# A change to a kernel

A Trainium2 kernel in raw Bass. Each change is traced through the code before it is run; then its result is given, and at the end why.

## The inputs

From the reference program:

~~~python
kernel_name = 'mk_dlrm_tower_d1_rec_r8_5b49fd'
~~~

The reference program's inputs, by name, type and shape:

~~~text
dense_ctx: float32 [512, 16]
ids: int32 [512, 32]
tbl_0: float32 [12500, 64]
tbl_1: float32 [125000, 64]
tbl_2: float32 [1000, 64]
tbl_3: float32 [12500, 64]
tbl_4: float32 [125000, 64]
tbl_5: float32 [1250, 64]
tbl_6: float32 [12500, 64]
tbl_7: float32 [1250, 64]
tbl_8: float32 [12500, 64]
tbl_9: float32 [125000, 64]
tbl_10: float32 [1250, 64]
tbl_11: float32 [1000, 64]
tbl_12: float32 [1000, 64]
tbl_13: float32 [1000, 64]
tbl_14: float32 [12500, 64]
tbl_15: float32 [1000, 64]
tbl_16: float32 [1250, 64]
tbl_17: float32 [1250, 64]
tbl_18: float32 [12500, 64]
tbl_19: float32 [1250, 64]
tbl_20: float32 [12500, 64]
tbl_21: float32 [1000, 64]
tbl_22: float32 [1250, 64]
tbl_23: float32 [1250, 64]
tbl_24: float32 [12500, 64]
tbl_25: float32 [1000, 64]
tbl_26: float32 [1000, 64]
tbl_27: float32 [1000, 64]
tbl_28: float32 [1250, 64]
tbl_29: float32 [1000, 64]
tbl_30: float32 [1000, 64]
tbl_31: float32 [1000, 64]
W_top1: float32 [272, 512]
b_top1: float32 [512]
W_top2: float32 [512, 256]
b_top2: float32 [256]
W_top3: float32 [256, 1]
L0_rec_W0: float32 [128, 1024]
L0_rec_b0: float32 [128]
L0_rec_W1: float32 [128, 2048]
L0_rec_b1: float32 [128]
L0_rec_W2: float32 [128, 2048]
L0_rec_b2: float32 [128]
~~~

## The kernel

This version passes the check below.

~~~python
from contextlib import ExitStack
import concourse.bass as bass
from concourse import mybir
FP32 = mybir.dt.float32
INT32 = mybir.dt.int32
ALU = mybir.AluOpType
ACT = mybir.ActivationFunctionType
B, NF, K = 512, 32, 64
C = 64
P = 128
Q = 32
DENSE = 16
BANK = 512
GROUPS = B // P
TILES = 8
SMP = 2 * TILES
STEPS = B // SMP
PAIRS = STEPS // 2
QUARTERS = 4
FQ = NF // QUARTERS
HF = NF // 2
D_COLS, L_COLS = 160, 128
X_AT = D_COLS + L_COLS
HALF = X_AT + HF
PROD = X_AT
BLOCKS = PROD // Q
ROW = 40
SHIFT = (0, 12, 24, 16)
SLOTS = 2 * D_COLS
A_COLS = L_COLS + HF
NS = NF + 1
W_SEQUENCE = ("w1d",) * 4 + ("x0",) + ("w0t",) * 3 + ("w1h",) * 2 + ("x1",) + ("w0z",) * 4 + ("v",) + ("x2",) \
    + ("d",) + ("w2c",) * 4 + ("x3",)
W_BANKS = sum(w[0] != "x" for w in W_SEQUENCE)
NTH = [W_SEQUENCE[:k].count(w) for k, w in enumerate(W_SEQUENCE)]
NSMALL = 9
NLATE = 3
T_BY_ACT, T_BY_DVE = (0, 2, 4, 6, 7), (1, 3, 5)
NA, ND = len(T_BY_ACT), len(T_BY_DVE)
LOOKUP_PAIRS = (GROUPS - 1) * QUARTERS // 2
HALF_B = B // 2
def dlrm_tower(nc, dense_ctx, ids, tables, W_top1, b_top1, W_top2, b_top2, W_top3,
               W0, b0, W1, b1, W2, b2, y_out):
    ctx = ExitStack()
    with ctx:
        def sb(name, shape, dt=FP32):
            return ctx.enter_context(nc.sbuf_tensor(name, shape, dt))
        def ps(name, shape):
            return ctx.enter_context(nc.psum_tensor(name, shape, FP32))
        def sem(name):
            return ctx.enter_context(nc.semaphore(name))
        X_flat = sb("X", [P, B // 2 * NF])
        X_fields = X_flat[:, :].rearrange("p (t f) -> p t f", f=NF)
        X_halves = X_flat[:, :].rearrange("p (u f) -> p u f", f=HF)
        G1_all = X_flat[:, :].rearrange("p (n y s) -> p n y s", n=STEPS, s=SMP)
        prod = sb("prod", [P, 2 * SMP * HALF])
        by_tile = [prod[:, :].rearrange("p (e t v c) -> p e t v c", e=2, v=2, c=HALF)[:, e] for e in range(2)]
        by_half = [p.rearrange("p t v c -> p (t v) c") for p in by_tile]
        fields = sb("fields", [P, 2, TILES, NS])
        PT = sb("PT", [P, SMP * PROD])
        PT_blocks = PT[:, :].rearrange("p (t b r) -> p t b r", t=TILES, r=Q)
        T_flat = sb("T_sb", [P, SLOTS * SMP])
        T_slots = T_flat[:, :].rearrange("p (c s) -> p c s", s=SMP)
        G2_flat = sb("G2_sb", [P, HF * B])
        G2_sb = G2_flat[:, :].rearrange("p (y b) -> p y b", y=HF)
        G2_parts = sb("G2_parts", [P, 2, HF * SMP])
        E_q = sb("E_q", [P, FQ, K])
        H_sb = sb("H_sb", [P, 2 * BANK])
        H_T = sb("H_T", [P, TILES, C])
        W1d = sb("W1d", [P, NF, C])
        W1h = sb("W1h", [P, HF, C])
        W2c = sb("W2c", [P, HF, P])
        W0T = sb("W0T", [P, 2 * BLOCKS, C])
        W0z = sb("W0z", [P, NF, C])
        V_T = sb("V_T", [P, 4, P])
        kept = sb("kept", [P, STEPS, NS * 4])
        b1_all = sb("b1_all", [P, C])
        ident = sb("ident", [P, P])
        ids_0 = sb("ids_0", [P, NF], INT32)
        ids_g = sb("ids_g", [P, NF], INT32)
        Wt3 = sb("Wt3", [P, 2])
        dT = sb("dT", [DENSE, B])
        b0_col = sb("b0_col", [P, 1])
        zb = sb("zb", [P, 3])
        zb64 = sb("zb64", [P, 3])
        bt1 = sb("bt1", [P, 4])
        bt2 = sb("bt2", [P, 2])
        E_0 = G2_flat[:, 0:NF * K].rearrange("p (z k) -> p z k", z=NF)
        W1_raw = G2_flat[:, 2048:4096].rearrange("p (i z) -> p i z", z=NF)
        W2_raw = G2_flat[:, 4096:6144].rearrange("p (i z) -> p i z", z=NF)
        W0_raw = G2_flat[:, 6144:7168].rearrange("p (i z) -> p i z", z=NF)
        W2_b1 = T_flat[:, 0:2048].rearrange("p (i z) -> p i z", z=NF)
        W0_sym = T_flat[0:C, 2048:2048 + 2 * PROD]
        d_raw = T_flat[:, 2624:2624 + GROUPS * DENSE].rearrange("p (g d) -> p g d", g=GROUPS)
        V_raw = T_flat[:, 2752:2752 + NF]
        Wt1 = prod[:, 0:1024].rearrange("p (a n) -> p a n", a=2)
        Wt2 = prod[:, 1024:2048].rearrange("p (a n) -> p a n", a=4)
        Wt1d = prod[0:DENSE, 2048:2560]
        zA = T_flat[:, 0:512]
        zB = T_flat[:, 512:1024]
        h1 = T_flat[:, 1024:3072].rearrange("p (m b) -> p m b", m=4)
        h2 = T_flat[:, 3072:4096].rearrange("p (m b) -> p m b", m=2)
        y_sb = T_flat[0:1, 4096:4608]
        psT = ps("psT", [P, 4, BANK])
        psX = ps("psX", [P, 4, BANK])
        small_in, late_in = sem("small_in"), sem("late_in")
        b1_in = sem("b1_in")
        w0_in, w1_in, w2_in, d_in = sem("w0_in"), sem("w1_in"), sem("w2_in"), sem("d_in")
        zeroed = sem("zeroed")
        v_products, v_raw = sem("v_products"), sem("v_raw")
        ids0_in, idsg_in = sem("ids0_in"), sem("idsg_in")
        identity = sem("identity")
        w0_sym = sem("w0_sym")
        zb_ready = sem("zb_ready")
        w_tr, w_evac = sem("w_tr"), sem("w_evac")
        first_rows = [sem(f"first_rows{q}") for q in range(QUARTERS)]
        rows_in = sem("rows_in")
        lookups_begun = sem("lookups_begun")
        x_tr = sem("x_tr")
        x_evac = [sem(f"x_evac{k}") for k in range(2)]
        px_ready, pt_ready = sem("px_ready"), sem("pt_ready")
        h_ready, h_evac, h_tr, ht_ready = sem("h_ready"), sem("h_evac"), sem("h_tr"), sem("ht_ready")
        t_ready, t_free = sem("t_ready"), sem("t_free")
        t_by_act, t_by_dve, t_stored = sem("t_by_act"), sem("t_by_dve"), sem("t_stored")
        g0_ready, g0_evac = sem("g0_ready"), sem("g0_evac")
        g1_sent = sem("g1_sent")
        turns = sem("turns")
        g2_ready, g2_copied, g2_added = sem("g2_ready"), sem("g2_copied"), sem("g2_added")
        z0_ready, z1_ready, z2_ready = sem("z0_ready"), sem("z1_ready"), sem("z2_ready")
        za_evac, zb_evac = sem("za_evac"), sem("zb_evac")
        h1_ready, h1_evac = sem("h1_ready"), sem("h1_evac")
        h2_ready, h2_evac = sem("h2_ready"), sem("h2_evac")
        y_ready, y_evac, y_sent = sem("y_ready"), sem("y_evac"), sem("y_sent")
        block = ctx.enter_context(nc.Block())
        def x_copy(copy, odd, bank, first_tile, first_field):
            rows = psX[C * odd:C * odd + C, bank, :].rearrange("p (a h s) -> p h s a", h=2, s=C)
            to = X_fields[:, bass.ds(first_tile, C), bass.ds(first_field + odd, FQ // 2, step=2)]
            for h in range(2):
                last = copy(to[C * h:C * h + C], rows[:, h])
            last.then_inc(x_evac[odd], 1)
        T_BANKS = [psT[:, 2:4], psX[:, 0:2], psX[:, 2:4], psT[:, 0:2], psT[:, 2:4], psX[:, 0:2], psT[:, 0:2], psT[:, 2:4]]
        def t_copy(copy, t):
            return copy(T_slots[:, :, 2 * t:2 * t + 2], T_BANKS[t][:, :, 0:SLOTS].rearrange("p h c -> p c h"))
        @block.sync
        def _(sp):
            sp.dma_start(ids_0[:, :], ids[0:P, :]).then_inc(ids0_in, 16)
            sp.dma_start(W1_raw.rearrange("p i z -> p (i z)"), W1).then_inc(w1_in, 16)
            sp.dma_start(W0_raw.rearrange("p i z -> p (i z)"), W0).then_inc(w0_in, 16)
            sp.dma_start(W2_raw.rearrange("p i z -> p (i z)"), W2).then_inc(w2_in, 16)
            sp.dma_start(d_raw, dense_ctx.rearrange("(g p) d -> p g d", p=P)).then_inc(d_in, 16)
            sp.dma_start(b1_all[:, :], b1[0:C].unsqueeze(0).broadcast_to([P, C])).then_inc(b1_in, 16)
            sp.dma_start(b0_col[0:C, :], b0[0:C].unsqueeze(1)).then_inc(small_in, 16)
            for r in (slice(0, C), slice(C, P)):
                sp.dma_start(zb[r, 0:1], b0[C:P].unsqueeze(1)).then_inc(small_in, 16)
                sp.dma_start(zb[r, 1:2], b1[C:P].unsqueeze(1)).then_inc(small_in, 16)
            sp.dma_start(zb[:, 2:3], b2.unsqueeze(1)).then_inc(small_in, 16)
            sp.dma_start(Wt3[:, :], W_top3.rearrange("(a p) o -> p (a o)", p=P),
                         allow_slow_non_contiguous=True).then_inc(small_in, 16)
            sp.dma_start(bt1[:, :], b_top1.rearrange("(m p) -> p m", p=P),
                         allow_slow_non_contiguous=True).then_inc(small_in, 16)
            sp.dma_start(bt2[:, :], b_top2.rearrange("(m p) -> p m", p=P),
                         allow_slow_non_contiguous=True).then_inc(small_in, 16)
            sp.sem_inc(t_free, 1)
            def keep_g1(n):
                sp.wait_ge(t_stored, n + 1)
                for v in range(2):
                    first = SMP * (D_COLS * v + L_COLS)
                    sp.dma_start(X_flat[C * v:C * v + C, bass.ds(n * (HF * SMP), HF * SMP)],
                                 T_flat[0:C, first:first + HF * SMP]).then_inc(g1_sent, 16)
                sp.wait_ge(g1_sent, 32 * (n + 1))
                sp.sem_inc(t_free, 1)
            with sp.Fori(0, STEPS - 1) as n:
                keep_g1(n)
            sp.dma_start(Wt1, W_top1[0:2 * P, :].rearrange("(a p) n -> p a n", p=P)).then_inc(late_in, 16)
            sp.dma_start(Wt1d, W_top1[2 * P:2 * P + DENSE, :]).then_inc(late_in, 16)
            sp.dma_start(Wt2, W_top2.rearrange("(a p) n -> p a n", p=P)).then_inc(late_in, 16)
            keep_g1(STEPS - 1)
            sp.wait_ge(y_evac, 1)
            sp.dma_start(y_out.rearrange("b o -> o b"), y_sb).then_inc(y_sent, 16)
            sp.wait_ge(y_sent, 16)
        @block.gpsimd
        def _(pool):
            nc.gpsimd.memset(ident[:, :], 0.0).then_inc(identity, 1)
            pool.wait_ge(identity, 1)
            nc.gpsimd.affine_select(out=ident[:, :], in_=ident[:, :], compare_op=ALU.not_equal, fill=1.0,
                                    base=0, pattern=[[-1, P]], channel_multiplier=1).then_inc(identity, 1)
            pool.wait_ge(ids0_in, 16)
            for z in range(NF):
                nc.gpsimd.indirect_dma_start(
                    out=E_0[:, z, :], out_offset=None, in_=tables[z],
                    in_offset=bass.IndirectOffsetOnAxis(ap=ids_0[:, z:z + 1], axis=0),
                ).then_inc(first_rows[z // FQ], 16)
            def lookups(g, q):
                if q == 0:
                    pool.wait_ge(x_tr, QUARTERS * g)
                    pool.sem_inc(lookups_begun, 1)
                    pool.dma_start(ids_g[:, :], ids[bass.ds(g * P, P), :]).then_inc(idsg_in, 16)
                    pool.wait_ge(idsg_in, 16 * g)
                else:
                    pool.wait_ge(x_tr, QUARTERS * g + q)
                pool.sem_inc(lookups_begun, 1)
                for z in range(FQ * q, FQ * q + FQ):
                    nc.gpsimd.indirect_dma_start(
                        out=E_q[:, z - FQ * q, :], out_offset=None, in_=tables[z],
                        in_offset=bass.IndirectOffsetOnAxis(ap=ids_g[:, z:z + 1], axis=0),
                    ).then_inc(rows_in, 16)
            with pool.Fori(1, GROUPS) as g:
                for q in range(QUARTERS):
                    lookups(g, q)
        @block.tensor
        def _(pe):
            mm = nc.tensor.matmul
            def transposed_to(out, rows, first, eye):
                n = rows.shape[1]
                return mm(out[first:first + n], rows, eye, start=True, stop=True, tile_position=(0, first))
            def x_transposes(rows, bank):
                for a in range(FQ // 2):
                    last = nc.tensor.transpose(psX[:, bank, P * a:P * a + P],
                                               rows[:, 2 * a:2 * a + 2, :].rearrange("s f k -> s (f k)"),
                                               ident[:, :])
                last.then_inc(x_tr, 1)
            def weight_bank(what, k, bank):
                if what == "w1d":
                    for zz in range(8):
                        for part in range(2):
                            last = transposed_to(bank[:, C * zz:C * zz + C], W1_raw[:, 0:C, 8 * k + zz], C * part,
                                                 ident[:, 0:C])
                if what == "w1h":
                    for zz in range(8):
                        for part in range(2):
                            last = transposed_to(bank[:, C * zz:C * zz + C], W1_raw[:, 0:C, HF * part + 8 * k + zz],
                                                 C * part, ident[:, C:P])
                if what == "w0t":
                    for b in range(8 * k, min(8 * k + 8, 2 * BLOCKS)):
                        for q in range(4):
                            last = transposed_to(bank[:, C * (b % 8):C * (b % 8) + C],
                                                 W0_sym[:, Q * b:Q * b + Q], Q * q, ident[0:C, 0:C])
                if what == "w0z":
                    for yy in range(8):
                        for j in range(4):
                            last = transposed_to(bank[:, C * yy:C * yy + C], W0_raw[:, :, 8 * k + yy], Q * j,
                                                 ident[:, C:P])
                if what == "v":
                    for j in range(4):
                        last = transposed_to(bank[:, 0:P], V_raw, Q * j, ident[:, :])
                if what == "d":
                    for g in range(GROUPS):
                        last = nc.tensor.transpose(bank[0:DENSE, P * g:P * g + P], d_raw[:, g, :], ident[:, :])
                if what == "w2c":
                    for a in range(4):
                        for part in range(2):
                            last = transposed_to(bank[:, P * a:P * a + P], W2_raw[:, 0:C, HF * part + 4 * k + a],
                                                 C * part, ident[:, :])
                last.then_inc(w_tr, 1)
            pe.wait_ge(identity, 2)
            banks = 0
            for place, what in enumerate(W_SEQUENCE):
                if what[0] == "x":
                    q = int(what[1])
                    pe.wait_ge(first_rows[q], 16 * FQ)
                    x_transposes(E_0[:, FQ * q:FQ * q + FQ, :], q)
                    continue
                if banks >= 4:
                    pe.wait_ge(w_evac, banks - 3)
                needs, value = {"w1d": (w1_in, 16), "w1h": (w1_in, 16), "w0t": (w0_sym, 1), "w0z": (w0_in, 16),
                                "v": (v_raw, 1), "d": (d_in, 16), "w2c": (w2_in, 16)}[what]
                pe.wait_ge(needs, value)
                weight_bank(what, NTH[place], psT[:, banks % 4, :])
                banks += 1
            def h_matmuls(m):
                pe.wait_ge(pt_ready, m + 1)
                pe.sem_inc(turns, 1)
                for blk in range(BLOCKS):
                    for q in range(4):
                        r = slice(Q * q, Q * q + Q)
                        for v in range(2):
                            last = mm(psX[C * v:C * v + C, q, 0:TILES * Q], W0T[r, BLOCKS * v + blk, :],
                                      PT_blocks[r, :, BLOCKS * v + blk, :],
                                      start=(blk == 0), stop=(blk == BLOCKS - 1), tile_position=(Q * q, C * v))
                last.then_inc(h_ready, 1)
            def h_transposes(m):
                pe.wait_ge(h_evac, m + 1)
                for t in range(TILES):
                    at = P * (t % 4)
                    last = nc.tensor.transpose(psX[:, t // 4, at:at + P], H_sb[:, P * t:P * t + P], ident[:, :])
                last.then_inc(h_tr, 1)
            def g0_matmuls(m, e):
                for t in range(TILES):
                    for h in range(2):
                        x = fields[C * h:C * h + C, e, t, :]
                        j, q = t % 4, t // 4
                        last = mm(psX[Q * j:Q * j + Q, 2 + h, NS * q:NS * (q + 1)], x[:, 0:NF], x,
                                  start=True, stop=True, tile_position=(C * h, Q * j))
                last.then_inc(g0_ready, 1)
            def t_matmuls(n, e):
                for t in range(TILES):
                    if t == 2:
                        pe.wait_ge(g0_evac, n + 1)
                    if t == 3:
                        pe.wait_ge(g2_copied, n + 1)
                    if t == 4:
                        pe.wait_ge(t_by_act, NA * n + 1)
                    if t in (5, 6):
                        pe.wait_ge(t_by_dve, ND * n + t - 4)
                    if t == 7:
                        pe.wait_ge(t_by_act, NA * n + 3)
                    pe.sem_inc(turns, 1)
                    for h in range(2):
                        r = slice(C * h, C * h + C)
                        weights = H_T[r, t, :]
                        out = T_BANKS[t][:, h, 0:SLOTS]
                        mm(out[0:C].rearrange("p (v c) -> p v c", v=2)[:, :, 0:A_COLS], weights,
                           by_tile[e][r, t, :, D_COLS:D_COLS + A_COLS], start=True, stop=True,
                           tile_position=(C * h, 0))
                        last = mm(out[C:P], weights, by_tile[e][r, t, :, 0:D_COLS], start=True, stop=True,
                                  tile_position=(C * h, C))
                    last.then_inc(t_ready, 1)
            def g2_matmuls(n, first, last_k):
                if first == 0:
                    pe.wait_ge(t_by_act, NA * (n + 1))
                    pe.wait_ge(t_by_dve, ND * (n + 1))
                    pe.sem_inc(t_stored, 1)
                low, high = slice(0, C), slice(C, P)
                cross = T_slots[low, :, :].rearrange("p (v c) s -> p v c s", v=2)[:, :, 0:L_COLS, :]
                for k in range(first, last_k):
                    start, stop = k == 0, k == HF - 1
                    mm(psT[low, 0, 0:HF * SMP], W1d[low, HF + k, :],
                       cross.rearrange("p v (z y) s -> p v z y s", y=HF)[:, :, :, k, :],
                       start=start, stop=stop, tile_position=(0, 0))
                    row = D_COLS * (k // 8) + HF * (k % 8)
                    mm(psT[high, 0, 0:HF * SMP], W1d[low, k, :], T_flat[low, SMP * row:SMP * (row + HF)],
                       start=start, stop=stop, tile_position=(0, C))
                    a, i = k // 4, k % 4
                    for v in range(2):
                        out = psT[C * v:C * v + C, 1, 0:HF * SMP]
                        row = D_COLS * v + ROW * i + SHIFT[a]
                        last = mm(out[:, SMP * 4 * a:], W1d[high, HF * v + k, :],
                                  T_flat[high, SMP * (row + 4 * a):SMP * (row + HF)],
                                  start=start, stop=stop and not a, tile_position=(C, C * v), skip_group_check=True)
                    if a:
                        for v in range(2):
                            out = psT[C * v:C * v + C, 1, 0:HF * SMP]
                            at = D_COLS * v + k
                            rows = T_flat[high, SMP * D_COLS * v:SMP * D_COLS * (v + 1)]\
                                .rearrange("p (i w s) -> p i w s", i=4, s=SMP)
                            if a == 1:
                                moving = rows[:, :, k, :]
                            else:
                                moving = rows[:, :, k:k + SHIFT[1] * (a - 1) + 1:SHIFT[1], :]\
                                    .rearrange("p i b s -> p b i s")
                            last = mm(out[:, 0:SMP * 4 * a], W1d[high, HF * v + k, :], moving,
                                      start=False, stop=stop, tile_position=(C, C * v), skip_group_check=True)
                if last_k == HF:
                    last.then_inc(g2_ready, 1)
            def tower_in_turn(n):
                turn = pe.snap(n % 2)
                with pe.If(turn < 1):
                    g0_matmuls(n, 0)
                    t_matmuls(n, 0)
                with pe.Else():
                    g0_matmuls(n, 1)
                    t_matmuls(n, 1)
            def step(n, lookups):
                pe.wait_ge(t_by_dve, ND * (n + 1))
                h_matmuls(n + 1)
                g2_matmuls(n, 0, 4)
                h_transposes(n + 1)
                if lookups:
                    pe.wait_ge(rows_in, 16 * FQ * (n + 1))
                    x_transposes(E_q, 3)
                g2_matmuls(n, 4, HF)
                if lookups:
                    for evac in x_evac:
                        pe.wait_ge(evac, QUARTERS + n + 1)
                pe.wait_ge(px_ready, n + 2)
                pe.wait_ge(ht_ready, n + 2)
                tower_in_turn(n + 1)
            pe.wait_ge(w_evac, W_BANKS)
            for evac in x_evac:
                pe.wait_ge(evac, QUARTERS)
            h_matmuls(0)
            h_transposes(0)
            pe.wait_ge(px_ready, 1)
            pe.wait_ge(ht_ready, 1)
            g0_matmuls(0, 0)
            t_matmuls(0, 0)
            with pe.Fori(0, 2 * LOOKUP_PAIRS) as n:
                step(n, True)
            with pe.Fori(2 * LOOKUP_PAIRS, STEPS - 1) as n:
                step(n, False)
            pe.wait_ge(t_by_dve, ND * STEPS)
            pe.wait_ge(g2_added, 2 + STEPS // 2)
            def z2(half):
                bank = psX[:, half, 0:HALF_B]
                for y in range(HF):
                    mm(bank, W2c[:, y, :], G2_sb[:, y, HALF_B * half:HALF_B * (half + 1)], start=(y == 0), stop=False)
                n0 = STEPS // 2 * half
                for j in range(4):
                    last = mm(bank.rearrange("p (n q j h) -> p n q j h", q=2, j=4, h=2)[:, :, :, j, :],
                              V_T[:, j, :],
                              kept[:, n0:n0 + STEPS // 2, 4 * NF:4 * NS].rearrange("p n (q h) -> p n q h", h=2),
                              start=False, stop=(j == 3))
                last.then_inc(z2_ready, 1)
            z2(0)
            g2_matmuls(STEPS - 1, 0, HF)
            pe.wait_ge(g1_sent, 32 * STEPS)
            for y in range(HF):
                for half in range(2):
                    n0 = STEPS // 2 * half
                    last = mm(psX[C * half:C * half + C, 2, 0:HALF_B].rearrange("p (n s) -> p n s", s=SMP),
                              W1h[:, y, :], G1_all[:, n0:n0 + STEPS // 2, y, :],
                              start=(y == 0), stop=(y == HF - 1), tile_position=(0, C * half))
            last.then_inc(z1_ready, 1)
            pe.wait_ge(g2_copied, STEPS + 1)
            for y in range(NF):
                c = 4 * y
                for j in range(4):
                    r = slice(Q * j, Q * j + Q)
                    for half in range(2):
                        n0 = STEPS // 2 * half
                        last = mm(psT[C * half:C * half + C, j, 0:C].rearrange("p (n c) -> p n c", c=4),
                                  W0z[r, y, :], kept[r, n0:n0 + STEPS // 2, c:c + 4],
                                  start=(y == 0), stop=(y == NF - 1), tile_position=(Q * j, C * half))
            last.then_inc(z0_ready, 1)
            pe.wait_ge(g2_added, 2 + STEPS)
            z2(1)
            pe.wait_ge(late_in, 16 * NLATE)
            pe.wait_ge(za_evac, 4)
            for m in range(4):
                cols = slice(P * m, P * m + P)
                mm(psT[:, m, :], Wt1[:, 0, cols], zA, start=True, stop=False)
                mm(psT[:, m, :], Wt1d[:, cols], dT[:, :], start=False, stop=False)
            pe.wait_ge(zb_evac, 2)
            for m in range(4):
                cols = slice(P * m, P * m + P)
                mm(psT[:, m, :], Wt1[:, 1, cols], zB, start=False, stop=True).then_inc(h1_ready, 1)
            for a in range(4):
                pe.wait_ge(h1_evac, a + 1)
                for m in range(2):
                    last = mm(psX[:, m, :], Wt2[:, a, P * m:P * m + P], h1[:, a, :],
                              start=(a == 0), stop=(a == 3))
                    if a == 3:
                        last.then_inc(h2_ready, 1)
            for a in range(2):
                pe.wait_ge(h2_evac, a + 1)
                last = mm(psX[0:1, 2, :], Wt3[:, a:a + 1], h2[:, a, :], start=(a == 0), stop=(a == 1))
            last.then_inc(y_ready, 1)
        @block.scalar
        def _(act):
            copy = nc.scalar.copy
            def weight_copy(what, k, bank):
                if what == "w1d":
                    last = copy(W1d[:, 8 * k:8 * k + 8, :], bank.rearrange("p (z o) -> p z o", o=C))
                if what == "w1h":
                    last = copy(W1h[:, 8 * k:8 * k + 8, :], bank.rearrange("p (z o) -> p z o", o=C))
                if what == "w0t":
                    n = min(8, 2 * BLOCKS - 8 * k)
                    last = copy(W0T[:, 8 * k:8 * k + n, :], bank[:, 0:C * n].rearrange("p (z o) -> p z o", o=C))
                if what == "w0z":
                    last = copy(W0z[:, 8 * k:8 * k + 8, :], bank.rearrange("p (z o) -> p z o", o=C))
                if what == "v":
                    act.wait_ge(zeroed, 1)
                    for j in range(4):
                        r = slice(Q * j, Q * j + Q)
                        last = copy(V_T[r, j, :], bank[r, 0:P])
                if what == "d":
                    for g in range(GROUPS):
                        cols = slice(P * g, P * g + P)
                        last = copy(dT[:, cols].rearrange("d (n t h) -> d h n t", h=2, t=TILES),
                                    bank[0:DENSE, cols].rearrange("d (h n t) -> d h n t", h=2, t=TILES))
                if what == "w2c":
                    last = copy(W2c[:, 4 * k:4 * k + 4, :], bank.rearrange("p (y o) -> p y o", o=P))
                last.then_inc(w_evac, 1)
            banks = 0
            for place, what in enumerate(W_SEQUENCE):
                if what[0] == "x":
                    q = int(what[1])
                    act.wait_ge(x_tr, q + 1)
                    x_copy(copy, 1, q, 0, FQ * q)
                    continue
                act.wait_ge(w_tr, banks + 1)
                weight_copy(what, NTH[place], psT[:, banks % 4, :])
                banks += 1
            act.wait_ge(small_in, 16 * NSMALL)
            act.sem_inc(g2_copied, 1)
            def h_copy(m):
                act.wait_ge(h_ready, m + 1)
                nc.scalar.activation(H_sb[:, :].rearrange("p (t q r) -> p q t r", t=TILES, r=Q),
                                     psX[:, :, 0:TILES * Q].rearrange("p q (t r) -> p q t r", r=Q), ACT.Identity,
                                     bias=b0_col[:, :]).then_inc(h_evac, 1)
            def g0_copy(m):
                act.wait_ge(g0_ready, m + 1)
                copy(kept[:, bass.ds(m, 1), :].rearrange("p n (c q h) -> p (n h) q c", q=2, h=2),
                     psX[:, 2:4, 0:2 * NS].rearrange("p h (q c) -> p h q c", q=2)).then_inc(g0_evac, 1)
            def t_copies(n):
                act.wait_ge(t_free, n + 1)
                for t in T_BY_ACT:
                    act.wait_ge(t_ready, TILES * n + t + 1)
                    t_copy(copy, t).then_inc(t_by_act, 1)
            def g2_copy(n):
                act.wait_ge(g2_ready, n + 1)
                act.wait_ge(g2_added, n + 2)
                copy(G2_parts[:, :, :], psT[:, 0:2, 0:HF * SMP]).then_inc(g2_copied, 1)
            def step(n, lookups):
                h_copy(n + 1)
                if lookups:
                    first_tile = act.snap((n // QUARTERS) * C + C)
                    first_field = act.snap((n % QUARTERS) * FQ)
                    act.wait_ge(x_tr, QUARTERS + n + 1)
                    for odd in range(2):
                        x_copy(copy, odd, 3, first_tile, first_field)
                g2_copy(n)
                g0_copy(n + 1)
                t_copies(n + 1)
            h_copy(0)
            g0_copy(0)
            t_copies(0)
            with act.Fori(0, 2 * LOOKUP_PAIRS) as n:
                step(n, True)
            with act.Fori(2 * LOOKUP_PAIRS, STEPS - 1) as n:
                step(n, False)
            act.wait_ge(zb_ready, 1)
            act.wait_ge(z2_ready, 1)
            act.wait_ge(g2_ready, STEPS)
            act.wait_ge(g1_sent, 32 * STEPS)
            g2_copy(STEPS - 1)
            def zb_copy(half):
                nc.scalar.activation(zB[:, HALF_B * half:HALF_B * (half + 1)], psX[:, half, 0:HALF_B], ACT.Identity,
                                     bias=zb64[:, 2:3]).then_inc(zb_evac, 1)
            zb_copy(0)
            act.wait_ge(z1_ready, 1)
            for half in range(2):
                r = slice(C * half, C * half + C)
                nc.scalar.activation(zA[C:P, HALF_B * half:HALF_B * (half + 1)], psX[r, 2, 0:HALF_B], ACT.Identity,
                                     bias=zb64[r, 1:2]).then_inc(za_evac, 1)
            act.wait_ge(z0_ready, 1)
            for half in range(2):
                r = slice(C * half, C * half + C)
                nc.scalar.activation(zA[0:C, HALF_B * half:HALF_B * (half + 1)]
                                     .rearrange("p (u j h) -> p j u h", j=4, h=2),
                                     psT[r, :, 0:C].rearrange("p j (u h) -> p j u h", h=2),
                                     ACT.Identity, bias=zb64[r, 0:1]).then_inc(za_evac, 1)
            act.wait_ge(z2_ready, 2)
            zb_copy(1)
            for m in range(4):
                act.wait_ge(h1_ready, m + 1)
                nc.scalar.activation(h1[:, m, :], psT[:, m, :], ACT.Relu, bias=bt1[:, m:m + 1]).then_inc(h1_evac, 1)
            for m in range(2):
                act.wait_ge(h2_ready, m + 1)
                nc.scalar.activation(h2[:, m, :], psX[:, m, :], ACT.Relu, bias=bt2[:, m:m + 1]).then_inc(h2_evac, 1)
            act.wait_ge(y_ready, 1)
            for g in range(GROUPS):
                cols = slice(P * g, P * g + P)
                last = copy(y_sb[:, cols].rearrange("o (h n t) -> o n t h", h=2, t=TILES),
                            psX[0:1, 2, cols].rearrange("o (n t h) -> o n t h", h=2, t=TILES))
            last.then_inc(y_evac, 1)
        @block.vector
        def _(dve):
            tt = nc.vector.tensor_tensor
            cp = nc.vector.tensor_copy
            nc.vector.memset(b0_col[C:P, :], 0.0)
            nc.vector.memset(V_T[:, :, :], 0.0).then_inc(zeroed, 1)
            nc.vector.memset(fields[:, :, :, NF:NS], 1.0)
            dve.wait_ge(w0_in, 16)
            w0 = W0_raw[0:C, :, :]
            def sym(out, z0, nz, y0, ny):
                return tt(out, w0[:, z0:z0 + nz, y0:y0 + ny],
                          w0[:, y0:y0 + ny, z0:z0 + nz].rearrange("p y z -> p z y"), ALU.add)
            for v in range(2):
                squares = W0_sym[:, PROD * v:PROD * v + D_COLS].rearrange("p (i w) -> p i w", w=ROW)
                for a in range(4):
                    z0 = HF * v + 4 * a
                    at = SHIFT[a] + 4 * a
                    cp(squares[:, :, at:at + 4], w0[:, z0:z0 + 4, z0:z0 + 4])
                    if a < 3:
                        sym(squares[:, :, at + 4:SHIFT[a] + HF], z0, 4, z0 + 4, HF - 4 * a - 4)
                last = sym(W0_sym[:, PROD * v + D_COLS:PROD * (v + 1)].rearrange("p (z y) -> p z y", y=HF),
                           8 * v, 8, HF, HF)
            last.then_inc(w0_sym, 1)
            dve.wait_ge(w2_in, 16)
            dve.wait_ge(b1_in, 16)
            tt(W2_b1, W2_raw, b1_all[:, :].unsqueeze(2).broadcast_to([P, C, NF]), ALU.mult).then_inc(v_products, 1)
            dve.wait_ge(v_products, 1)
            nc.vector.tensor_reduce(V_raw, W2_b1.rearrange("p i z -> p z i"), mybir.AxisListType.X, ALU.add)\
                .then_inc(v_raw, 1)
            dve.wait_ge(small_in, 16 * NSMALL)
            nc.vector.tensor_scalar_mul(zb64[:, :], zb[:, :], float(K)).then_inc(zb_ready, 1)
            def times(out, x, z0, nz, y0, ny):
                shape = [P, x.shape[1], nz, ny]
                return tt(out, x[:, :, z0:z0 + nz].unsqueeze(3).broadcast_to(shape),
                          x[:, :, y0:y0 + ny].unsqueeze(2).broadcast_to(shape), ALU.mult)
            def cross(e, first_tile, v, y0, ny):
                x = X_fields[:, bass.ds(first_tile, TILES), :]
                out = by_tile[e][:, :, v, D_COLS:X_AT].rearrange("p t (z y) -> p t z y", y=HF)
                return times(out[:, :, :, y0:y0 + ny], x, 8 * v, 8, HF + y0, ny)
            def square(e, a, x, out, y0, ny):
                rows = out.rearrange("p u (i w) -> p u i w", w=ROW)
                return times(rows[:, :, :, SHIFT[a] + y0:SHIFT[a] + y0 + ny], x, 4 * a, 4, y0, ny)
            def x_of(e, first_tile):
                cp(fields[:, e, :, 0:NF], X_fields[:, bass.ds(first_tile, TILES), :])
                return cp(by_half[e][:, :, X_AT:HALF], X_halves[:, bass.ds(2 * first_tile, SMP), :])
            def products(e, first_tile):
                x = X_halves[:, bass.ds(2 * first_tile, SMP), :]
                for a in range(4):
                    square(e, a, x, by_half[e][:, :, 0:D_COLS], 4 * a, HF - 4 * a)
                for v in range(2):
                    cross(e, first_tile, v, 0, HF)
                x_of(e, first_tile).then_inc(px_ready, 1)
            def ht_sum(m):
                dve.wait_ge(h_tr, m + 1)
                nc.vector.tensor_reduce(H_T[:, :, :], psX[:, 0:2, :].rearrange("p b (t v o) -> p (b t) o v", v=2, o=C),
                                        mybir.AxisListType.X, ALU.add).then_inc(ht_ready, 1)
            def t_copies(n):
                dve.wait_ge(t_free, n + 1)
                for t in T_BY_DVE:
                    dve.wait_ge(t_ready, TILES * n + t + 1)
                    t_copy(cp, t).then_inc(t_by_dve, 1)
            def transposes(e):
                return nc.vector.transpose(PT[:, :].rearrange("p (u c) -> p u c", c=PROD),
                                           by_half[e][:, :, 0:PROD])
            for q in range(QUARTERS):
                dve.wait_ge(x_tr, q + 1)
                x_copy(cp, 0, q, 0, FQ * q)
                for evac in x_evac:
                    dve.wait_ge(evac, q + 1)
                v = q // 2
                x = X_fields[:, 0:TILES, HF * v:HF * v + HF]
                out = by_tile[0][:, :, v, 0:D_COLS]
                for a in range(4):
                    y0, y1 = max(4 * a, 8 * (q % 2)), 8 * (q % 2) + 8
                    if y0 < y1:
                        square(0, a, x, out, y0, y1 - y0)
                if v:
                    for u in range(2):
                        cross(0, 0, u, 8 * (q % 2), 8)
            x_of(0, 0).then_inc(px_ready, 1)
            dve.wait_ge(px_ready, 1)
            transposes(0).then_inc(pt_ready, 1)
            dve.sem_inc(g2_added, 2)
            products(1, TILES)
            ht_sum(0)
            dve.wait_ge(px_ready, 2)
            dve.wait_ge(h_ready, 1)
            transposes(1).then_inc(pt_ready, 1)
            def add(n):
                dve.wait_ge(g2_copied, n + 2)
                part = G2_parts[:, :, :].rearrange("p k (y s) -> p k y s", s=SMP)
                tt(G2_sb[:, :, bass.ds(n * SMP, SMP)], part[:, 0], part[:, 1], ALU.add).then_inc(g2_added, 1)
            def step(n, e, quarters):
                t_copies(n)
                if quarters is not None:
                    for evac in x_evac:
                        dve.wait_ge(evac, quarters)
                dve.wait_ge(t_ready, TILES * (n + 1))
                products(e, dve.snap((n + 2) * TILES))
                ht_sum(n + 1)
                dve.wait_ge(px_ready, n + 3)
                dve.wait_ge(h_ready, n + 2)
                transposes(e).then_inc(pt_ready, 1)
                add(n)
            with dve.Fori(0, LOOKUP_PAIRS) as r:
                for e in range(2):
                    step(2 * r + e, e, dve.snap(((r + 1) // QUARTERS) * QUARTERS + QUARTERS))
            for evac in x_evac:
                dve.wait_ge(evac, QUARTERS * GROUPS)
            with dve.Fori(LOOKUP_PAIRS, PAIRS - 1) as r:
                for e in range(2):
                    step(2 * r + e, e, None)
            t_copies(STEPS - 2)
            ht_sum(STEPS - 1)
            add(STEPS - 2)
            t_copies(STEPS - 1)
            add(STEPS - 1)
_TABLES = [f"tbl_{f}" for f in range(NF)]
_INS = ["dense_ctx", "ids", *_TABLES, "W_top1", "b_top1", "W_top2", "b_top2", "W_top3",
        "L0_rec_W0", "L0_rec_b0", "L0_rec_W1", "L0_rec_b1", "L0_rec_W2", "L0_rec_b2"]
def kernel(**inputs):
    import numpy as _np
    import concourse.bacc as _bacc
    from concourse import mybir as _mybir
    from concourse.bass_utils import run_bass_kernel_spmd as _run
    nc = _bacc.Bacc("TRN2", target_bir_lowering=False, num_devices=1)
    arrays, aps = {}, {}
    for name in _INS:
        a = _np.ascontiguousarray(inputs[name])
        arrays[f"in_{name}"] = a
        aps[name] = nc.dram_tensor(f"in_{name}", a.shape, _mybir.dt.from_np(a.dtype), kind="ExternalInput").ap()
    y = nc.dram_tensor("y", [B, 1], _mybir.dt.float32, kind="ExternalOutput").ap()
    dlrm_tower(nc, aps["dense_ctx"], aps["ids"], [aps[t] for t in _TABLES],
               aps["W_top1"], aps["b_top1"], aps["W_top2"], aps["b_top2"], aps["W_top3"],
               aps["L0_rec_W0"], aps["L0_rec_b0"], aps["L0_rec_W1"], aps["L0_rec_b1"],
               aps["L0_rec_W2"], aps["L0_rec_b2"], y)
    r = _run(nc, [arrays], core_ids=[0])
    return r.results[0]["y"]
~~~

## The check

Each version is built for the chip and then run in the instruction-level simulator with its race detector on. The run must end, and the outputs must be finite and agree with the reference within bounds. A version can fail by a data race, a semaphore race, a deadlock, NaN or inf, wrong values, a read of memory that it has not written, or a refusal by the build. The simulator fills memory that was never written with NaN and refuses most reads of bytes that still belong to an earlier tile.

## Change 1, to the kernel above

~~~diff
--- before.py
+++ after.py
@@ -34,6 +34,7 @@
 W_BANKS = sum(w[0] != "x" for w in W_SEQUENCE)
 NTH = [W_SEQUENCE[:k].count(w) for k, w in enumerate(W_SEQUENCE)]
 NSMALL = 9
+ARRIVAL = (2, 3, 0, 1)
 NLATE = 3
 T_BY_ACT, T_BY_DVE = (0, 2, 4, 6, 7), (1, 3, 5)
 NA, ND = len(T_BY_ACT), len(T_BY_DVE)
@@ -119,6 +120,7 @@
         x_tr = sem("x_tr")
         x_evac = [sem(f"x_evac{k}") for k in range(2)]
         px_ready, pt_ready = sem("px_ready"), sem("pt_ready")
+        first_products, pt_first = sem("first_products"), sem("pt_first")
         h_ready, h_evac, h_tr, ht_ready = sem("h_ready"), sem("h_evac"), sem("h_tr"), sem("ht_ready")
         t_ready, t_free = sem("t_ready"), sem("t_free")
         t_by_act, t_by_dve, t_stored = sem("t_by_act"), sem("t_by_dve"), sem("t_stored")
@@ -132,8 +134,9 @@
         h2_ready, h2_evac = sem("h2_ready"), sem("h2_evac")
         y_ready, y_evac, y_sent = sem("y_ready"), sem("y_evac"), sem("y_sent")
         block = ctx.enter_context(nc.Block())
+        FIRST_X = [psX[:, 0, :], psX[:, 1, :], psX[:, 2, :], psT[:, 0, :]]
         def x_copy(copy, odd, bank, first_tile, first_field):
-            rows = psX[C * odd:C * odd + C, bank, :].rearrange("p (a h s) -> p h s a", h=2, s=C)
+            rows = bank[C * odd:C * odd + C].rearrange("p (a h s) -> p h s a", h=2, s=C)
             to = X_fields[:, bass.ds(first_tile, C), bass.ds(first_field + odd, FQ // 2, step=2)]
             for h in range(2):
                 last = copy(to[C * h:C * h + C], rows[:, h])
@@ -185,11 +188,12 @@
             nc.gpsimd.affine_select(out=ident[:, :], in_=ident[:, :], compare_op=ALU.not_equal, fill=1.0,
                                     base=0, pattern=[[-1, P]], channel_multiplier=1).then_inc(identity, 1)
             pool.wait_ge(ids0_in, 16)
-            for z in range(NF):
-                nc.gpsimd.indirect_dma_start(
-                    out=E_0[:, z, :], out_offset=None, in_=tables[z],
-                    in_offset=bass.IndirectOffsetOnAxis(ap=ids_0[:, z:z + 1], axis=0),
-                ).then_inc(first_rows[z // FQ], 16)
+            for q in ARRIVAL:
+                for z in range(FQ * q, FQ * q + FQ):
+                    nc.gpsimd.indirect_dma_start(
+                        out=E_0[:, z, :], out_offset=None, in_=tables[z],
+                        in_offset=bass.IndirectOffsetOnAxis(ap=ids_0[:, z:z + 1], axis=0),
+                    ).then_inc(first_rows[q], 16)
             def lookups(g, q):
                 if q == 0:
                     pool.wait_ge(x_tr, QUARTERS * g)
@@ -215,7 +219,7 @@
                 return mm(out[first:first + n], rows, eye, start=True, stop=True, tile_position=(0, first))
             def x_transposes(rows, bank):
                 for a in range(FQ // 2):
-                    last = nc.tensor.transpose(psX[:, bank, P * a:P * a + P],
+                    last = nc.tensor.transpose(bank[:, P * a:P * a + P],
                                                rows[:, 2 * a:2 * a + 2, :].rearrange("s f k -> s (f k)"),
                                                ident[:, :])
                 last.then_inc(x_tr, 1)
@@ -252,13 +256,37 @@
                             last = transposed_to(bank[:, P * a:P * a + P], W2_raw[:, 0:C, HF * part + 4 * k + a],
                                                  C * part, ident[:, :])
                 last.then_inc(w_tr, 1)
+            def h_part(blk, v, start, stop):
+                for q in range(4):
+                    r = slice(Q * q, Q * q + Q)
+                    last = mm(psX[C * v:C * v + C, q, 0:TILES * Q], W0T[r, BLOCKS * v + blk, :],
+                              PT_blocks[r, :, BLOCKS * v + blk, :],
+                              start=start, stop=stop, tile_position=(Q * q, C * v))
+                return last
+            def h_first(early):
+                if early:
+                    for evac in x_evac:
+                        pe.wait_ge(evac, 3)
+                pe.wait_ge(pt_first, 2 if early else 4)
+                squares, crosses = range(D_COLS // Q), range(D_COLS // Q, BLOCKS)
+                low, high = (crosses, squares) if early else (squares, crosses)
+                for i in range(len(squares)):
+                    for v, blocks in enumerate((low, high)):
+                        if i < len(blocks):
+                            last = h_part(blocks[i], v, early and i == 0, not early and i == len(blocks) - 1)
+                if not early:
+                    last.then_inc(h_ready, 1)
             pe.wait_ge(identity, 2)
             banks = 0
             for place, what in enumerate(W_SEQUENCE):
                 if what[0] == "x":
-                    q = int(what[1])
+                    i = int(what[1])
+                    q = ARRIVAL[i]
+                    if i == 3:
+                        pe.wait_ge(w_evac, W_BANKS)
+                        h_first(True)
                     pe.wait_ge(first_rows[q], 16 * FQ)
-                    x_transposes(E_0[:, FQ * q:FQ * q + FQ, :], q)
+                    x_transposes(E_0[:, FQ * q:FQ * q + FQ, :], FIRST_X[i])
                     continue
                 if banks >= 4:
                     pe.wait_ge(w_evac, banks - 3)
@@ -367,7 +395,7 @@
                 h_transposes(n + 1)
                 if lookups:
                     pe.wait_ge(rows_in, 16 * FQ * (n + 1))
-                    x_transposes(E_q, 3)
+                    x_transposes(E_q, psX[:, 3, :])
                 g2_matmuls(n, 4, HF)
                 if lookups:
                     for evac in x_evac:
@@ -375,10 +403,9 @@
                 pe.wait_ge(px_ready, n + 2)
                 pe.wait_ge(ht_ready, n + 2)
                 tower_in_turn(n + 1)
-            pe.wait_ge(w_evac, W_BANKS)
             for evac in x_evac:
                 pe.wait_ge(evac, QUARTERS)
-            h_matmuls(0)
+            h_first(False)
             h_transposes(0)
             pe.wait_ge(px_ready, 1)
             pe.wait_ge(ht_ready, 1)
@@ -474,9 +501,9 @@
             banks = 0
             for place, what in enumerate(W_SEQUENCE):
                 if what[0] == "x":
-                    q = int(what[1])
-                    act.wait_ge(x_tr, q + 1)
-                    x_copy(copy, 1, q, 0, FQ * q)
+                    i = int(what[1])
+                    act.wait_ge(x_tr, i + 1)
+                    x_copy(copy, 1, FIRST_X[i], 0, FQ * ARRIVAL[i])
                     continue
                 act.wait_ge(w_tr, banks + 1)
                 weight_copy(what, NTH[place], psT[:, banks % 4, :])
@@ -508,7 +535,7 @@
                     first_field = act.snap((n % QUARTERS) * FQ)
                     act.wait_ge(x_tr, QUARTERS + n + 1)
                     for odd in range(2):
-                        x_copy(copy, odd, 3, first_tile, first_field)
+                        x_copy(copy, odd, psX[:, 3, :], first_tile, first_field)
                 g2_copy(n)
                 g0_copy(n + 1)
                 t_copies(n + 1)
@@ -618,30 +645,43 @@
             def transposes(e):
                 return nc.vector.transpose(PT[:, :].rearrange("p (u c) -> p u c", c=PROD),
                                            by_half[e][:, :, 0:PROD])
-            for q in range(QUARTERS):
-                dve.wait_ge(x_tr, q + 1)
-                x_copy(cp, 0, q, 0, FQ * q)
+            def first_transposes(v, first, last):
+                return nc.vector.transpose(PT[:, :].rearrange("p (t v c) -> p t v c", v=2, c=PROD)[:, :, v, first:last],
+                                           by_tile[0][:, :, v, first:last])
+            for i, q in enumerate(ARRIVAL):
+                dve.wait_ge(x_tr, i + 1)
+                x_copy(cp, 0, FIRST_X[i], 0, FQ * q)
                 for evac in x_evac:
-                    dve.wait_ge(evac, q + 1)
-                v = q // 2
+                    dve.wait_ge(evac, i + 1)
+                v, odd = q // 2, q % 2
                 x = X_fields[:, 0:TILES, HF * v:HF * v + HF]
                 out = by_tile[0][:, :, v, 0:D_COLS]
                 for a in range(4):
-                    y0, y1 = max(4 * a, 8 * (q % 2)), 8 * (q % 2) + 8
+                    y0, y1 = max(4 * a, 8 * odd), 8 * odd + 8
                     if y0 < y1:
-                        square(0, a, x, out, y0, y1 - y0)
-                if v:
-                    for u in range(2):
-                        cross(0, 0, u, 8 * (q % 2), 8)
+                        last = square(0, a, x, out, y0, y1 - y0)
+                if v == 0:
+                    last = cross(0, 0, odd, 0, HF)
+                last.then_inc(first_products, 1)
+                dve.wait_ge(first_products, i + 1)
+                if odd:
+                    first_transposes(v, 0, D_COLS).then_inc(pt_first, 1)
+                if v == 0:
+                    first_transposes(odd, D_COLS, PROD).then_inc(pt_first, 1)
             x_of(0, 0).then_inc(px_ready, 1)
-            dve.wait_ge(px_ready, 1)
-            transposes(0).then_inc(pt_ready, 1)
+            dve.sem_inc(pt_ready, 1)
             dve.sem_inc(g2_added, 2)
             products(1, TILES)
-            ht_sum(0)
             dve.wait_ge(px_ready, 2)
             dve.wait_ge(h_ready, 1)
-            transposes(1).then_inc(pt_ready, 1)
+            for first in (0, TILES // 2):
+                if first:
+                    ht_sum(0)
+                tiles = slice(first, first + TILES // 2)
+                last = nc.vector.transpose(
+                    PT[:, :].rearrange("p (t v c) -> p t v c", v=2, c=PROD)[:, tiles],
+                    by_tile[1][:, tiles, :, 0:PROD])
+            last.then_inc(pt_ready, 1)
             def add(n):
                 dve.wait_ge(g2_copied, n + 2)
                 part = G2_parts[:, :, :].rearrange("p k (y s) -> p k y s", s=SMP)
~~~

### Trace

1. Hunks, in order.
- `ARRIVAL = (2, 3, 0, 1)`, the order of the first group's field quarters.
- Semaphores `first_products`, `pt_first`.
- `FIRST_X`: psX banks 0, 1, 2 and psT bank 0; `x_copy` takes a bank AP instead of an index.
- Pool: the first 32 gathers into `E_0` go in `ARRIVAL` order.
- PE: `x_transposes` takes a bank AP; `h_part`/`h_first` split the first H product in psX banks 0-3; the `w_evac` wait moves in front of the fourth x; `h_matmuls(0)` becomes `h_first(False)`.
- ACT: `x_copy` by `FIRST_X[i]`, field `FQ * ARRIVAL[i]`; loop copies use `psX[:, 3, :]`.
- DVE: partial products and partial transposes into `PT`; `sem_inc(pt_ready, 1)`; the second transposes are halved, with `ht_sum(0)` between the halves.

2. Gathers. For q = 2, 3, 0, 1, z runs `FQ*q` to `FQ*q+7` and each gather increments `first_rows[q]` by 16, so 128 = `16 * FQ` per quarter. PE waits `first_rows[ARRIVAL[i]]` and transposes `E_0[:, 8q:8q+8]`. ACT and DVE copy to `first_field = FQ*q`. The three sides name the same quarter, so the permutation agrees.

3. The bank AP. `bank[C*odd:C*odd+C]` is a [64, 512] view; `(a h s)` with h=2, s=64 gives a=4, the same shape as before. `psX[:, 3, :]` in the loops reproduces the old bank.

4. Does the fourth x overwrite live data in psT bank 0? `W_BANKS` is 4+3+2+4+1+1+4 = 19; index 16 is the last weight bank in psT bank 0. `pe.wait_ge(w_evac, W_BANKS)` runs in the i == 3 branch before `x_transposes`. "x3" is the last entry of `W_SEQUENCE`, so all 19 evacuations are reached by ACT before its own x3. The next writer of psT bank 0 is `t_matmuls` at t = 3, after PE has waited both `x_evac` ≥ 4. Closed. ACT reads partitions 64-127 and DVE 0-63 of that bank, different quadrants, which the Trainium skill's PSUM page states may be accessed together.

5. Does early H clash with the evacuation of psX 0-2? `h_first(True)` waits both `x_evac` ≥ 3, so both halves of banks 0, 1, 2 are read. Bank 3 has had no earlier use. No clash.

6. DVE trips by hand.
- i=0, q=2: v=1, odd=0; squares a=0 (columns 0-8) and a=1 (4-8). Increments `first_products` to 1; no transpose.
- i=1, q=3: v=1, odd=1; squares a=0,1,2 (8-16), a=3 (12-16). After `first_products` ≥ 2, `first_transposes(1, 0, 160)`, giving `pt_first` 1.
- i=2, q=0: v=0; its squares and `cross(0, 0, 0, 0, HF)`, fields 0-7 times 16-31; the latter came in trips 0 and 1. `first_transposes(0, 160, 288)`, `pt_first` 2.
- i=3, q=1: the rest of v=0's squares and `cross` u=1, fields 8-15 times 16-31. Transposes (0, 0, 160) and (1, 160, 288), `pt_first` 4.

Packed square rows cover 0-16, 16-28, 32-40 and 28-32, so all 40 columns are written before each transpose reads 160.

7. Same-engine read after write: only the last product of a trip increments. The skill's Vector page warns that the drain does not make this safe. Each transpose follows `dve.wait_ge(first_products, i + 1)` on the last product; the PSUM page gives the VectorE queue as strict FIFO, so earlier products are covered. X reads follow `x_evac` ≥ i+1 on both semaphores. Closed.

8. Block addresses. 160 = 5 blocks, 128 = 4, whole 32x32 blocks. `PT` viewed `(t v c)` with c=288 puts block b of half v at 9v+b, which is what `PT_blocks[r, :, BLOCKS*v+blk, :]` reads. Is the operand legal? Input and output shapes are equal ([P, 8, 160] and [P, 8, 128]), step one innermost, dim 0 the partitions, all SBUF. The later [P, 4, 2, 288] operands have three free dims, the count `times` also passes, and both sides match.

9. `h_first(True)` at `pt_first` ≥ 2: low = crosses 5-8, high = squares 0-4. Available are v=0 columns 160-288 and v=1 columns 0-160; match. i=0 has start True for both v; i=4 runs only v=1. At `h_first(False)` with `pt_first` ≥ 4, low = squares, high = crosses; start False everywhere; stop at i=4 for v=0, i=3 for v=1. Each half gets all nine blocks once.

10. Do the start flags erase a sum? Bank q, v=0 covers partitions 0-63, v=1 64-127: separate quadrants, one start each. Between the two calls PE writes only psT bank 0, so the open sums in psX survive. For fixed bank q the row tile is always Q*q; different row tiles use different banks.

11. `last.then_inc(h_ready, 1)` sits on v=0, q=3, i=4. v=1's final matmuls were issued earlier; the skill's TensorE page states matmuls complete in program order, so `h_ready` covers both halves. Can DVE's trip 3 write `PT` under early reads? It waits `x_tr` ≥ 4, incremented by a PE transpose behind all early matmuls, so no.

12. Deadlock. PE at i=3 needs `w_evac` 19; ACT gets there after x2 (`x_tr` 3), which PE has already issued. `pt_first` 2 needs DVE trip 2, which needs `x_tr` 3 and ACT's third copy. DVE trip 3 needs `x_tr` 4, issued after `h_first(True)`. `h_first(False)` needs `x_evac` 4 and `pt_first` 4, neither waiting on it. No cycle.

13. `dve.sem_inc(pt_ready, 1)` fires without engine completion. Does a wait rely on it? The first wait on `pt_ready` is now `h_matmuls(1)` for 2, which needs the second increment too, put on the last half transpose. `h_first` uses `pt_first`. The early increment proves nothing of the last transposes and is asked to prove nothing.

14. Moved `ht_sum(0)`. DVE waits `px_ready` 2 and `h_ready` 1, transposes tiles 0-3, waits `h_tr` 1, reduces, then transposes tiles 4-7. `h_ready` 1 means PE has finished reading `PT`. `h_tr` needs only ACT's `h_evac` 1 and PE. `ht_ready` 1 then frees PE; `g0_matmuls` writes psX 2-3 and t=1 writes psX 0-1 after that wait. `pt_ready` 2 follows both halves by FIFO order. Closed.

15. Removed `dve.wait_ge(px_ready, 1)`: its old duty was the transpose of `by_tile[0]`, taken over by `first_products`. `products(1, TILES)` writes the other half of `prod` and reads X covered by `x_evac` 4. PE still waits `px_ready` 1 before `fields` and `by_tile[0]`.

16. Weighing: no fault is left open. The riskiest new access is the partial sum held in psX across the fourth x transposes; it is closed by `FIRST_X[3]` being psT bank 0 and by the `x_evac` ≥ 3 wait. The remaining doubt is builder acceptance of the four-dim transpose. The forecast is that it passes.

Verdict before the run: it passes the check (chance of passing: 88 in 100).

### Result

The version read memory that it had not written, or went out of bounds.

~~~text
RuntimeError: Attempt to read data for psum tensor psX (id: 2) accessed memory that's partially uninitialized
~~~

## Trying a fix

The message reports a read of psX that is partly unwritten; it gives no bank or instruction. In `t_matmuls`, partitions 0-63 receive `A_COLS` = 144 columns per half, at 0-143 and 160-303, while `t_copy` reads all 320. At t = 2, h = 1 the bank is psX 3. There `h_part` has filled columns 0-255 and `g0_matmuls` 0-65, so 304-319 have no writer. The fourth x transposes used to fill that bank; `psT[:, 0, :]` as the last entry of `FIRST_X` removed them. The likely failing read is therefore ACT's first t = 2 copy. A repair can write those 16 columns before H opens. Moving an earlier x to bank 3 would only expose another psX bank. An initial DVE memset keeps every transfer; the other T banks still receive full-width transposes or weights.

~~~diff
--- before.py
+++ after.py
@@ -589,4 +589,5 @@
             nc.vector.memset(V_T[:, :, :], 0.0).then_inc(zeroed, 1)
             nc.vector.memset(fields[:, :, :, NF:NS], 1.0)
+            nc.vector.memset(psX[0:C, 3, D_COLS + A_COLS:SLOTS], 0.0)
             dve.wait_ge(w0_in, 16)
             w0 = W0_raw[0:C, :, :]
~~~

`D_COLS + A_COLS` is 304, so the memset covers exactly the gap up to `SLOTS`. It precedes all DVE increments of `x_evac` and `pt_first`, for which PE waits before touching bank 3, and ACT's t = 2 read follows PE's `t_ready`. The start flags clear bits, not data. The new access is fp32 and collides with nothing. The main remaining risk is a fault in the split transposes or partial sums that the stopped run had hidden. Chance of passing: 87 in 100.

The patched version passed the check.

The run confirms that the added memset is enough for this check. The message names no instruction, but the patch writes only columns 304-319 of psX bank 3 on partitions 0-63, and in the printed code the first read of them is ACT's first t = 2 copy, so the pass bears the cause out. The patched version was not run on a chip. The patch only quiets the check, since nothing uses the 16 columns; it gives up no part of the change and adds one DVE instruction. "would only expose another psX bank" is false for banks 0 and 1: `h_transposes` fills both, so either one's x could move to bank 3.

## Why change 1 failed

The deciding rule comes from the message: every byte that a copy out of PSUM reads must have been written, whether or not its value is used. Before the change, the full-width x write protected the copy's gap, and the loop's own x transposes come only after the first `t_copies(0)`.

Only the checker objects. In partitions 0-63, `cross` takes slots below `L_COLS`, the other low operand ends at slot 128 of each half, and `keep_g1` sends 128-143. Nothing consumes the gap.

The trace in hindsight. Step 5 stood on the spot: "Bank 3 has had no earlier use. No clash." It treated a fresh bank as safe because nothing live could be overwritten, and did not ask which later read had counted on the old contents. Step 14 then followed `g0_matmuls` and the T matmuls as writers of psX, but no step visited `t_copy`, the reader.

Setting `T_BANKS[t][:, :, 0:SLOTS]` beside `[:, :, 0:A_COLS]` would have shown two gaps of 16 columns on partitions 0-63, to be compared with the earlier writers of each bank.

Step 16's "no fault is left open" is false, because the unwritten gap was open. The step ranked the partial sum in psX as the riskiest access and placed the remaining doubt in the transpose's dimensions. The passing run bears both out as sound. Moving `FIRST_X[3]` to psT, which step 16 credits with protecting the sums, also took away a full-width write. The patched version keeps psT bank 0 for the fourth x and fills the gap by memset.

To carry over. When a change moves a full-width PSUM write to another bank, list every later read of the bank left behind and compare its exact columns and partitions with the writes that remain, including gaps whose values nothing uses.
